# A change to a kernel

A Trainium2 kernel in Tile. Each change is traced through the code before it is run; then its result is given, and at the end why.

## The inputs

The reference program's inputs, by name, type and shape:

~~~text
x: float32 [4, 256, 256]
ctx_1024: float32 [4, 4096, 256]
L0_xattn_Wq1: float32 [256, 512]
L0_xattn_Wk1: float32 [256, 512]
L0_xattn_Wv1: float32 [256, 512]
L0_xattn_Wk2: float32 [256, 512]
L0_xattn_Wv2: float32 [256, 512]
L0_xattn_Wo: float32 [512, 256]
L0_xattn_bo: float32 [256]
L0_attn_ln_w: float32 [256]
L0_attn_ln_b: float32 [256]
L0_attn_r_w1: float32 [256, 128]
L0_attn_r_b1: float32 [128]
L0_attn_r_w2: float32 [128, 1]
L0_attn_r_b2: float32 [1]
L0_attn_Wq: float32 [256, 256]
L0_attn_bq: float32 [256]
L0_attn_Wk: float32 [256, 256]
L0_attn_bk: float32 [256]
L0_attn_Wv: float32 [256, 256]
L0_attn_bv: float32 [256]
L0_attn_Wo: float32 [256, 256]
L0_attn_bo: float32 [256]
L0_attn_in_w: float32 [256, 1024]
L0_attn_conv_w: float32 [512, 4]
L0_attn_conv_b: float32 [512]
L0_attn_xproj_w: float32 [512, 48]
L0_attn_dt_w: float32 [16, 512]
L0_attn_dt_b: float32 [512]
L0_attn_A_log: float32 [512, 16]
L0_attn_Dp: float32 [512]
L0_attn_out_w: float32 [512, 256]
L0_ffn_router_w: float32 [8, 256]
L0_ffn_w_gate: float32 [8, 512, 256]
L0_ffn_w_up: float32 [8, 512, 256]
L0_ffn_w_down: float32 [8, 256, 512]
~~~

## The kernel

This version passes the check below. Parts that the changes do not touch are left out, as marked.

~~~python
from contextlib import ExitStack
import concourse.bass as bass
import concourse.tile as tile
from concourse import mybir
from concourse.masks import make_identity
from concourse._compat import with_exitstack
F32 = mybir.dt.float32
AF = mybir.ActivationFunctionType
ALU = mybir.AluOpType
AX = mybir.AxisListType
PSUM = bass.MemoryType.PSUM
P = 128
B, T, D = 4, 256, 256
S = 4096
NT = B * T // P
KD = D // P
H, HD = 8, 64
INNER = H * HD
NKEY = S + T
AH, AHD = 16, 16
KTOP = T // 4
NBOT = T - KTOP
DIN, DS, DC, DTR = 512, 16, 4, 16
NDT = DIN // P
NSS = B * NBOT
E, HID = 8, 512
# ... lines 27 to 29 left out
def bc(ap, axis, n):
    ap = ap.unsqueeze(axis)
    shape = list(ap.shape)
    shape[axis] = n
    return ap.to_broadcast(shape)
@with_exitstack
def perceiver_layer(ctx: ExitStack, tc: tile.TileContext, a: dict, out: bass.AP):
    nc = tc.nc
    const = ctx.enter_context(tc.tile_pool(name="const", bufs=1))
    resid = ctx.enter_context(tc.tile_pool(name="resid", bufs=1))
    small = ctx.enter_context(tc.tile_pool(name="small", bufs=2))
# ... lines 41 to 47 stand in the diff
    ones = const.tile([P, P], F32, name="ones")
    nc.gpsimd.memset(ones, 1.0)
# ... lines 50 to 53 left out
    def row_bc(name):
        t = const.tile([P, D], F32, name=f"{name}_bc")
# ... lines 56 to 117 left out
            st = small.tile([P, 6], F32, name="st")
# ... lines 119 to 137 left out
    def scaled(dst, src, rs, nm):
        for t in range(src.shape[1]):
            nc.scalar.activation(
                dst[:, t, :], src[:, t, :], AF.Identity, bias=nm[:, t : t + 1],
                scale=rs[:, t : t + 1],
# ... lines 143 to 147 left out
    def bank(name):
        return ps_m.tile([P, 512], F32, tag="m", name=name)
    def router(b, st):
# ... lines 151 to 155 left out
        one = small.tile([P, 2], F32, name="one")
# ... lines 157 to 162 left out
        ps = bank("psxn")
# ... lines 164 to 183 left out
        ps = bank("psh")
# ... lines 185 to 190 left out
        ps = bank("pssc")
# ... lines 192 to 216 left out
        ps = bank("psn")
# ... lines 218 to 223 left out
        nc.vector.scalar_tensor_tensor(
            out=pos, in0=ps[:, 0:2], scalar=float(NBOT), in1=low, op0=ALU.add, op1=ALU.subtract
        )
        nc.vector.tensor_tensor(pos, pos, top, ALU.mult)
        nc.vector.tensor_tensor(pos, pos, low, ALU.add)
        perm = bg.tile([P, 2, T], F32, tag="r0", name="perm")
        nc.vector.tensor_tensor(
            perm, bc(cs["posid"], 1, 2), bc(pos, 2, T), ALU.is_equal
        )
        yield 3.0, 0
        ua = st["ua"] = bg.tile([P, KD, T], F32, tag="ua", name="ua")
        ps = bank("psg")
        for c in range(KD):
            for h in range(2):
                nc.tensor.matmul(
                    ps[:, c * T : (c + 1) * T], xn2[:, h, c * P : (c + 1) * P], perm[:, h, :],
                    start=(h == 0), stop=(h == 1),
                )
        for c in range(KD):
            nc.scalar.activation(
                ua[:, c, :], ps[:, c * T : (c + 1) * T], AF.Identity,
                bias=cs["ln_b"][:, c : c + 1], scale=cs["ln_w"][:, c : c + 1],
            )
        permT = st["permT"] = bg.tile([P, 2, T], F32, tag="permT", name="permT")
        ps = bank("pspt")
        for q in range(2):
            for h in range(2):
                nc.tensor.transpose(
                    ps[:, q * T + h * P : q * T + (h + 1) * P],
                    perm[:, h, q * P : (q + 1) * P], ident,
# ... lines 254 to 263 stand in the diff
            yield 2.0, 0
        ua, dsort = st["ua"], st["dsort"]
        yield 3.0, 0
        qk = bg.tile([P, 2, KD, KTOP], F32, tag="r4", name="qk")
        ps = bank("psqk")
        for i, wt in enumerate((awq, awk)):
            for m in range(KD):
                for c in range(KD):
                    nc.tensor.matmul(
                        ps[:, (i * KD + m) * KTOP : (i * KD + m + 1) * KTOP],
                        wt[:, c, m * P : (m + 1) * P], ua[:, c, NBOT:],
                        start=(c == 0), stop=(c == KD - 1),
                    )
        for i, (bias, s) in enumerate(((cs["bqs"], AHD ** -0.5), (cs["bk"], 1.0))):
            for m in range(KD):
                nc.scalar.activation(
                    qk[:, i, m, :], ps[:, (i * KD + m) * KTOP : (i * KD + m + 1) * KTOP],
                    AF.Identity, bias=bias[:, m : m + 1], scale=s,
# ... lines 282 to 285 left out
        for m in range(KD):
            t = bg.tile([P, 8, KTOP], F32, tag=f"r{2 + m}", name=f"kbd{m}")
            nc.gpsimd.tensor_tensor(
                t, bc(qk[:, 1, m, :], 1, 8), bc(cs["hmask"], 2, KTOP), ALU.mult
# ... lines 290 to 293 left out
        ps = bank("psva")
# ... lines 295 to 308 left out
        ps = bank("psas")
# ... lines 310 to 324 left out
        ps = bank("psat")
# ... lines 326 to 332 left out
        ps = bank("psao")
        for m in range(KD):
            r = slice(m * KTOP, (m + 1) * KTOP)
# ... lines 336 to 341 left out
        nc.vector.tensor_tensor(
            oa, ps[:, : HH * AHD].rearrange("p (h d) -> p h d", d=AHD), bc(sm, 2, AHD), ALU.mult
# ... lines 344 to 346 left out
        ps = bank("psoT")
        nc.tensor.transpose(ps[:, :P], oa.rearrange("p h d -> p (h d)"), ident)
# ... lines 349 to 354 left out
        ps = bank("psad")
        for c in range(KD):
            nc.tensor.matmul(
                ps[P - KTOP :, :D], oaT[:, c, :], awo[:, c, :],
                start=(c == 0), stop=(c == KD - 1),
            )
        nc.vector.tensor_tensor(
            dsort[P - KTOP :, 1, :], ps[P - KTOP :, :D], cs["abo"][P - KTOP :, :], ALU.add
        )
# ... lines 364 to 370 stand in the diff
        zs = st["zs"] = bg.tile([P, NDT, NBOT], F32, tag="zs", name="zs")
        delta = st["delta"] = bg.tile([P, NDT, NBOT], F32, tag="delta", name="delta")
        def in_w(m):
            t = bg.tile(
                [P, 2, KD, P], F32, tag="ws" if m < 3 else "y", name="in_w",
# ... lines 376 to 382 stand in the diff
                    ],
                )
            return t
        def conv(m, xi):
            w, y = cs["conv_w"], xc[:, m, :]
            nc.gpsimd.tensor_scalar(
                out=y, in0=xi[:, 0:NBOT], scalar1=w[:, m, 0:1],
                scalar2=cs["conv_b"][:, m : m + 1], op0=ALU.mult, op1=ALU.add,
            )
            for j in range(1, DC):
                t = bg.tile([P, NBOT], F32, tag="r5", name="tap")
                nc.gpsimd.tensor_scalar(
                    out=t, in0=xi[:, j : j + NBOT], scalar1=w[:, m, j : j + 1], scalar2=None,
                    op0=ALU.mult,
                )
                nc.gpsimd.tensor_tensor(y, y, t, ALU.add)
# ... lines 399 to 404 left out
        for m in range(NDT):
            if m:
                yield 3.0, 0
            if m == 1:
                st["dt_w"] = stream(a["dt_w"], [DTR, DIN], "dt_w")
            ps = bank("psin")
# ... lines 411 to 426 left out
        ps = bank("pspr")
# ... lines 428 to 455 left out
        nc.scalar.activation(ev, ev, AF.Exp, scale=-1.0)
# ... lines 457 to 465 left out
    def ssm_scan(b, st):
        SG = 2
        xc, delta, y = st["xc"], st["delta"], st["y"]
        das, dbs, bbs, cbs = {}, {}, {}, {}
        def load(k, o):
            if k < K:
                t = bg.tile(
                    [P, SG, NBOT], F32, tag=("bb", "cb")[o], name=("bb", "cb")[o], bufs=2
                )
                nc.sync.dma_start(
                    out=t, in_=st["bcd"][o, SG * k : SG * (k + 1), :].partition_broadcast(P)
                )
                (bbs, cbs)[o][k] = t
        def make(i):
# ... lines 480 to 483 left out
            for j in range(2):
# ... lines 485 to 488 left out
                for s in range(SG):
                    nc.scalar.activation(
                        da[:, s, :], delta[:, m, :], AF.Exp,
                        scale=cs["amat"][:, m, SG * k + s : SG * k + s + 1],
                    )
                db = dbs[k, m] = bg.tile([P, SG, NBOT], F32, tag=tags[1][j], name="db")
                nc.gpsimd.tensor_tensor(db, bbs[k], bc(xc[:, m, :], 1, SG), ALU.mult)
        def scan(k, m):
            da, db = das[k, m], dbs[k, m]
# ... lines 498 to 502 left out
        def output(k, m):
            db = dbs[k, m]
# ... lines 505 to 507 left out
        K = DS // SG
# ... lines 509 to 515 left out
        for i in range(2 * K):
# ... lines 517 to 522 left out
            if h:
                load(k + 1, 1)
                load(k + 2, 0)
            make(i + 2)
    def ssm_scan_late(b, st):
        SG = 4
        K = DS // SG
        pool = late["pool"]
        xc, delta, y = st["xc"], st["delta"], st["y"]
        das, spread = {}, {}
        def load(k):
            if k < K:
                for o, name in enumerate(("bbl", "cbl")):
                    t = spread[k, o] = pool.tile([P, SG, NBOT], F32, tag=name, name=name, bufs=2)
                    nc.scalar.dma_start(
                        out=t,
                        in_=st["bcd"][o, SG * k : SG * (k + 1), :].partition_broadcast(P),
                    )
        def decay(i):
            k, m = divmod(i, NDT)
            if k < K:
                das[i] = pool.tile([P, SG, NBOT], F32, tag="dal", name="da", bufs=2)
                for s in range(SG):
                    nc.scalar.activation(
                        das[i][:, s, :], delta[:, m, :], AF.Exp,
                        scale=cs["amat"][:, m, SG * k + s : SG * k + s + 1],
# ... lines 549 to 560 stand in the diff
                    out=db[:, s, :], data0=das[i][:, s, :], data1=db[:, s, :],
# ... lines 562 to 583 stand in the diff
        for q, n in ((0, P), (1, NBOT - P)):
            for m in range(NDT):
                nc.tensor.matmul(
                    ps[:n, q * D : (q + 1) * D], zs[:, m, q * P : q * P + n],
                    ow[m // 2][:, m % 2, :], start=(m == 0), stop=(m == NDT - 1),
                )
            nc.scalar.copy(dsort[:n, q, :], ps[:n, q * D : (q + 1) * D])
        yield 2.5, 0.7
        ps = bank("psback")
        for h in range(2):
            for q in range(2):
                nc.tensor.matmul(
                    ps[:, h * D : (h + 1) * D], permT[:, q, h * P : (h + 1) * P],
# ... lines 597 to 599 left out
        nc.vector.tensor_tensor(xb, xb, ps, ALU.add)
    done = set()
    late = {}
    def routed(b):
        st = {}
# ... lines 605 to 607 left out
        start(attention(b, st))
        front = ssm_front(b, st)
# ... lines 610 to 615 stand in the diff
        done.add(b)
    now = [0.0]
    active = []
    def start(g):
        active.append([g, now[0], 0.0])
    def start_first(g):
        active.insert(0, [g, now[0], 0.0])
    def slot(budget):
        for item in list(active):
            if item[1] <= now[0] and item[2] <= budget:
                budget -= item[2]
                step(item)
    def step(item):
# ... lines 629 to 631 left out
        else:
            item[1:] = now[0] + r[0], r[1]
    QK = NKEY // 4
# ... lines 635 to 642 stand in the diff
    with ExitStack() as s1:
        ctp = s1.enter_context(tc.tile_pool(name="xctx", bufs=4))
        wk = s1.enter_context(tc.tile_pool(name="xwk", bufs=2))
        ps_s = s1.enter_context(tc.tile_pool(name="ps_s", bufs=1, space=PSUM))
        def load_weights(G, names, tag, bufs):
            hp = G % NHP
            t = wk.tile([P, len(names), KD, P], F32, tag=tag, name=tag, bufs=bufs)
            for i, name in enumerate(names):
                nc.sync.dma_start(
                    out=t[:, i],
                    in_=a[name].rearrange("(c p) m -> p c m", p=P)[:, :, hp * P : (hp + 1) * P],
# ... lines 654 to 660 stand in the diff
            t = ctp.tile([P, KD, CK], F32, tag="ctx", name="ctx")
            nc.sync.dma_start(
                out=t,
# ... lines 664 to 670 stand in the diff
                in_=a["x"][b].rearrange("(h p) d -> p h d", p=P),
            )
        bo_bc = row_bc("xbo")
# ... lines 674 to 683 stand in the diff
            xb = x_sb[:, 2 * b : 2 * b + 2, :]
            mv = moments(xb)
# ... lines 686 to 688 left out
            nc.gpsimd.tensor_tensor(xb, xb, bc(bo_bc, 1, 2), ALU.add)
            yield
        def turn_x(b):
            x1Ts[b] = wk.tile([P, KD, T], F32, tag="x1T", name="x1T", bufs=1)
            ps = bank("psx1")
            for c in range(KD):
                for h in range(2):
                    nc.tensor.transpose(
                        ps[:, c * T + h * P : c * T + (h + 1) * P],
# ... lines 698 to 706 stand in the diff
                kts[G][:, :, k0 : k0 + n].rearrange("p q (k i) -> p q k i", i=32),
                ps.rearrange("p (k q i) -> p q k i", q=4, i=32),
            )
        def k_chunk(G, g):
            b = G // NHP
            if G not in kts:
                kts[G] = wk.tile([P, 4, QK], F32, tag="kt", name="kt")
            ct = load_ctx(b, g)
            ps = ps_m.tile([P, 512], F32, tag="m", name="psk")
            for c in range(KD):
                nc.tensor.matmul(
                    ps, wqk[G][:, 0, c, :], ct[:, c, :],
# ... lines 719 to 721 left out
        def k_self(G):
            x1T = x1Ts[G // NHP]
# ... lines 724 to 738 stand in the diff
            v = wk.tile([P, n, P], F32, tag=f"v{n}", name="v", bufs=NCH if g < NCH else 1)
            ps = ps_m.tile([P, 512], F32, tag="m", name="psv")
            if g < NCH:
                ct = load_ctx(b, g)
            for i in range(n):
                for c in range(KD):
# ... lines 745 to 748 left out
                    nc.tensor.matmul(
                        ps[:, i * P : (i + 1) * P], lhsT, wv[G][:, w, c, :],
# ... lines 751 to 753 left out
                v.rearrange("p k d -> p (k d)"), ps[:, : n * P]
            )
# ... lines 756 to 770 stand in the diff
                wk.tile([P, QK], F32, tag=f"sp{j}", name=f"sp{j}") for j in range(2)
# ... lines 772 to 796 stand in the diff
            if n % 32 == 0:
                lss[b] = fin.tile([P, NHP, 8, 2], F32, tag="ls", name="ls", bufs=2)
            for j in range(2):
                nc.scalar.activation(
                    sps[n][j], sps[n][j], AF.Exp, bias=nbs[n][:, j : j + 1],
                    accum_out=lss[b][:, hp, s, j : j + 1],
                )
        def turn(n, j):
            m, i = divmod(n, 4)
            if i == 0:
                pts[m, j] = wk.tile([P, 4, QK], F32, tag=f"pt{j}", name=f"pt{j}", bufs=1)
            nc.vector.transpose(pts[m, j][:, i, :], sps[n][j])
        def values(m, j0, j1):
            if j0 == 0:
# ... lines 811 to 820 stand in the diff
                G, half = divmod(m, 2)
                b, hp = divmod(G, NHP)
                if half == 0:
                    aos[b, hp] = fin.tile([P, T], F32, tag="ao", name="ao", bufs=NHP + 1)
                nc.scalar.copy(aos[b, hp][:, half * P : (half + 1) * P], pos[m])
                if m % 8 == 7:
                    start_first(finish_batch(b))
        def finish_batch(b):
            yield 1.0, 0.5
            ps = bank("psl")
            nc.tensor.matmul(
                ps[:32, :64], dm, lss[b].rearrange("p h s j -> p (h s j)"),
                start=True, stop=True,
            )
            rl = fin.tile([32, NHP, 8, 2], F32, tag="rl", name="rl")
            nc.vector.reciprocal(rl.rearrange("p h s j -> p (h s j)"), ps[:32, :64])
            def spread(hp):
                dg = fin.tile([32, 2, 8, 32], F32, tag="x1", name="dg")
                nc.vector.tensor_tensor(
                    dg, bc(rl[:, hp].rearrange("p s j -> p j s"), 3, 32),
                    bc(bc(dm[:32, :], 1, 8), 1, 2), ALU.mult,
# ... lines 842 to 844 left out
            for hp in range(NHP):
                yield 1.5, 0.5
                ps = bank("psr")
                for j in range(2):
                    nc.tensor.matmul(
                        ps[j * HD : (j + 1) * HD, :T], ones[:32, :HD],
# ... lines 851 to 865 left out
            nc.vector.tensor_tensor(xb, xb, ps, ALU.add)
            start(routed(b))
        with tc.manual_schedule():
# ... lines 869 to 877 left out
            wv[0] = load_v(0)
            N = 8 * NG
            for n in range(N + 2):
                G, s = divmod(n, 8)
                new, old = n < N, 1 <= n <= N
                pieces, took = [], 1.75
                if s == 5 and G + 1 < NG:
                    wv[G + 1] = load_v(G + 1)
                if s % 4 == 1:
                    m, took = n // 4 - 1, 1.95
                    if m >= 0:
                        pieces = [
                            lambda i=i: values(m, i, min(i + 9, NJ)) for i in range(0, NJ, 9)
                        ]
                elif 2 <= s <= 4 and G < NG:
                    pieces = [
                        lambda g=g: v_chunk(G, g) for g in range(3 * s - 6, 3 * s - 3)
                    ]
# ... lines 896 to 901 stand in the diff
                        7: [lambda: k_self(G + 1)]
                        + [lambda g=g: k_chunk(G + 1, g) for g in range(6, 8)],
                    }[s]
                def piece(i):
                    if i < len(pieces):
                        pieces[i]()
                        now[0] += took
                if new:
                    scores(n)
                    now[0] += 2.1
                if old:
                    exps(n - 1)
# ... lines 914 to 944 stand in the diff
                        turn(n - 1, 0)
                        turn(n - 1, 1)
# ... lines 947 to 954 left out
    with ExitStack() as s4, tc.manual_schedule():
# ... lines 956 to 964 stand in the diff
        late["pool"] = s4.enter_context(tc.tile_pool(name="late", bufs=1))
        def load_expert(e):
            ts = []
            for name, n, m in (("gateT", KD, HID), ("upT", KD, HID), ("downT", NHC, D)):
                t = fw.tile([P, n, m], F32, tag=name, name=name)
                view = a[name].rearrange("e (c p) m -> p e c m", p=P)
                if isinstance(e, int):
                    nc.sync.dma_start(out=t, in_=view[:, e])
                else:
                    nc.sync.dma_start(
                        out=bc(t, 1, 1), in_=view[:, bass.ds(e, 1)]
                    )
                ts.append(t)
            return ts
# ... lines 979 to 985 left out
        def ranks(lg, n, name):
            rk = fp.tile([P, n, E], F32, name=f"rk{name}")
            gt = fp.tile([P, n, E, E], F32, name=f"gt{name}")
            eq = fp.tile([P, n, E, E], F32, name=f"eq{name}")
            other, own = bc(lg, 2, E), bc(lg, 3, E)
            nc.vector.tensor_tensor(gt, other, own, ALU.is_gt)
            nc.vector.tensor_tensor(eq, other, own, ALU.is_equal)
            nc.vector.tensor_tensor(eq, eq, bc(before, 1, n), ALU.mult)
            nc.vector.tensor_tensor(gt, gt, eq, ALU.add)
            nc.vector.tensor_reduce(out=rk, in_=gt, axis=AX.X, op=ALU.add)
            return rk
        def weights_of(lg, rk, n, name):
            comb = fp.tile([P, n, E], F32, name=f"comb{name}")
            two = fp.tile([P, n, E], F32, name=f"two{name}")
# ... lines 1000 to 1003 left out
            nc.vector.tensor_reduce(out=mx, in_=lg, axis=AX.X, op=ALU.max)
            nc.vector.tensor_tensor(comb, lg, bc(mx, 2, E), ALU.subtract)
            nc.scalar.activation(comb, comb, AF.Exp)
            nc.vector.tensor_tensor(comb, comb, two, ALU.mult)
            sm = fp.tile([P, n], F32, name=f"fsm{name}")
            nc.vector.tensor_reduce(out=sm, in_=comb, axis=AX.X, op=ALU.add)
            nc.vector.reciprocal(sm, sm)
            nc.vector.tensor_scalar_mul(sm, sm, 0.5)
            nc.vector.tensor_tensor(comb, comb, bc(sm, 2, E), ALU.mult)
            return comb, two
# ... lines 1014 to 1020 stand in the diff
                            ps[:, (2 * c + j) * P : (2 * c + j + 1) * P],
                            x4[:, t + j, c * P : (c + 1) * P], ident,
                        )
                nc.scalar.copy(
                    x4T[:, :, t * P : (t + 2) * P], ps.rearrange("p (c i) -> p c i", c=KD)
                )
# ... lines 1027 to 1033 stand in the diff
                        ps[:, t * E : (t + 1) * E], x4T[:, c, t * P : (t + 1) * P],
                        routerT[:, c, :], start=(c == 0), stop=(c == KD - 1),
                    )
            nc.vector.tensor_copy(lg.rearrange("p t e -> p (t e)"), ps[:, : n * E])
            return lg
        def gated(pg, pu, out, n):
            sg = fk.tile([P, 512], F32, name="sg")
            nc.scalar.activation(sg[:, :n], pg[:, :n], AF.Tanh, scale=0.5)
            nc.vector.scalar_tensor_tensor(
                out=sg[:, :n], in0=sg[:, :n], scalar=1.0, in1=pg[:, :n],
# ... lines 1044 to 1049 stand in the diff
            layernorm(x4[:, :4, :], x_sb[:, :4, :])
            yield 1.0
# ... lines 1052 to 1054 left out
            x4d = dram.tile([n * P, D], F32, name="x4d", bufs=1)
# ... lines 1056 to 1063 left out
            yield 2.0
            prev = fp.tile([P, n + 1, E], F32, name="prev")
# ... lines 1066 to 1072 stand in the diff
            )
            nc.tensor.matmul(
# ... lines 1075 to 1078 left out
            full = fp.tile([P, E, n], F32, name="full")
            nblk = fp.tile([P, E], F32, name="nblk")
            nc.vector.tensor_tensor(full, bc(num, 2, n), bc(i128, 1, E), ALU.is_gt)
            nc.vector.tensor_reduce(out=nblk, in_=full, axis=AX.X, op=ALU.add)
            bb = fp.tile([P, E, E], F32, name="bbe")
            sb = fp.tile([P, E], F32, name="sbe")
            nc.vector.tensor_tensor(bb, before, bc(nblk, 1, E), ALU.mult)
            nc.vector.tensor_reduce(out=sb, in_=bb, axis=AX.X, op=ALU.add)
            end = fp.tile([P, E], F32, name="ende")
            nc.vector.tensor_tensor(end, sb, nblk, ALU.add)
            past = fp.tile([1, NB, E], F32, name="past")
            nc.vector.tensor_tensor(
                past, bc(end[:1], 1, NB), bc(iblk[:1], 2, E), ALU.is_le
            )
            eb = fp.tile([1, NB], F32, name="eb")
            nc.vector.tensor_reduce(out=eb, in_=past, axis=AX.X, op=ALU.add)
            ebi = fp.tile([1, NB], I32, name="ebi")
            nc.vector.tensor_scalar(
                out=ebi, in0=eb, scalar1=float(E - 1), scalar2=None, op0=ALU.min
            )
            weights = {}
            def load(j):
                if j < NB:
                    e = nc.values_load(
                        ebi[0:1, j : j + 1], engines=[mybir.EngineType.SP],
                        min_val=0, max_val=E - 1,
                    )
                    weights[j] = load_expert(e)
# ... lines 1107 to 1109 left out
            slot = fp.tile([P, n, E], F32, name="slot")
# ... lines 1111 to 1117 left out
            for dst, src in ((sl, slot), (wt, comb)):
                for k in range(2):
                    nc.vector.scalar_tensor_tensor(
                        out=mine[:, k], in0=rk, scalar=float(k), in1=src,
                        op0=ALU.is_equal, op1=ALU.mult,
                    )
                nc.vector.tensor_reduce(out=dst, in_=mine, axis=AX.X, op=ALU.add)
# ... lines 1125 to 1127 left out
            over = fp.tile([P, 2 * n, NB - 1], F32, name="over")
            nc.vector.tensor_tensor(
                over, bc(slf, 2, NB - 1), bc(e128[:, 1:], 1, 2 * n), ALU.is_ge
            )
            blk = fp.tile([P, 2 * n], F32, name="blk")
            nc.vector.tensor_reduce(out=blk, in_=over, axis=AX.X, op=ALU.add)
            place = fp.tile([P, 2 * n], F32, name="place")
            nc.vector.scalar_tensor_tensor(
                out=place, in0=blk, scalar=-float(P), in1=slf, op0=ALU.mult, op1=ALU.add
            )
            inb = fp.tile([P, 2, n, NB], F32, name="inb")
            nc.vector.tensor_tensor(
                inb.rearrange("p k t j -> p (k t) j"), bc(blk, 2, NB), bc(iblk, 1, 2 * n),
                ALU.is_equal,
            )
            nc.vector.tensor_tensor(inb, inb, bc(bc(tokids, 1, 2), 3, NB), ALU.mult)
            at = fp.tile([P, 2 * n, P], F32, name="at")
            nc.vector.tensor_tensor(
# ... lines 1146 to 1152 stand in the diff
                    start=(i == 0), stop=(i == 2 * n - 1),
                )
            tok = fp.tile([P, NB], I32, name="tok")
            nc.vector.tensor_copy(tok, ps[:, :NB])
            yield 2.0
            ys = dram.tile([NB * P, D], F32, name="ysd", bufs=1)
            xgs, xTs, hs = {}, {}, {}
            def gather(j):
                if j < NB:
                    xgs[j] = fp.tile([P, D], F32, tag="xg", name="xg", bufs=4)
                    nc.gpsimd.indirect_dma_start(
                        out=xgs[j], out_offset=None, in_=x4d,
                        in_offset=bass.IndirectOffsetOnAxis(ap=tok[:, j : j + 1], axis=0),
                    )
# ... lines 1167 to 1180 stand in the diff
                            ps[:, m * P : (m + 1) * P],
# ... lines 1182 to 1218 stand in the diff
            gs = {}
            for i in range(2 * n + 2):
                if i < 2 * n:
                    t, k = divmod(i, 2)
                    g = gs[i] = fp.tile([P, D], F32, tag="yg", name="yg", bufs=4)
                    nc.gpsimd.indirect_dma_start(
                        out=g, out_offset=None, in_=ys,
                        in_offset=bass.IndirectOffsetOnAxis(
                            ap=sli[:, k * n + t : k * n + t + 1], axis=0
                        ),
                    )
                if i >= 2:
                    t, k = divmod(i - 2, 2)
                    nc.vector.scalar_tensor_tensor(
                        out=x_sb[:, t, :], in0=gs[i - 2], scalar=wt[:, k, t : t + 1],
                        in1=x_sb[:, t, :], op0=ALU.mult, op1=ALU.add,
# ... lines 1235 to 1238 left out
        routerT = fp.tile([P, KD, E], F32, name="routerT_sb")
        nc.sync.dma_start(out=routerT, in_=a["routerT"].rearrange("(c p) m -> p c m", p=P))
        before = fp.tile([P, E, E], F32, name="before")
        nc.gpsimd.memset(before, 1.0)
        nc.gpsimd.affine_select(
            out=before, in_=before, compare_op=ALU.is_gt, fill=0.0, base=0,
            pattern=[[1, E], [-1, E]], channel_multiplier=0,
        )
        iblk = iota("iblk", [NB], [[1, NB]])
        i128 = iota("i128", [NG6], [[P, NG6]])
        e128 = iota("e128", [NB], [[P, NB]])
        tokids = fp.tile([P, NG6], F32, name="tokids")
        nc.gpsimd.iota(
            tokids, pattern=[[P, NG6]], base=0, channel_multiplier=1,
# ... lines 1253 to 1266 stand in the diff
                for n0 in range(0, nt * P, 512):
# ... lines 1268 to 1274 stand in the diff
                                    pp[:, :n], wt[:, c, m * P : (m + 1) * P],
                                    x4T[:, c, n0 : n0 + n], start=(c == 0), stop=(c == KD - 1),
                                )
                        sg = fk.tile([P, 512], F32, name="sg")
                        gated(pg, pu, hT[:, m, n0 : n0 + n], n)
                        yield n * 0.0067
# ... lines 1281 to 1287 stand in the diff
                            start=(m == 0), stop=(m == NHC - 1),
                        )
                    nc.vector.scalar_tensor_tensor(
                        out=x_sb[:, t0 + t, :], in0=pd[:, :D], scalar=comb[:, t, e : e + 1],
                        in1=x_sb[:, t0 + t, :], op0=ALU.mult, op1=ALU.add,
                    )
                    if e == E - 1:
                        nc.sync.dma_start(out=outr[:, t0 + t, :], in_=x_sb[:, t0 + t, :])
                    yield 1.72
        for took in ordered():
            now[0] += took
            slot(5.0)
        while B - 1 not in done:
            now[0] += 1.0
            slot(5.0)
        for took in experts(NT - 2, 2):
            now[0] += took
            slot(5.0)
        while active:
            now[0] += 1.0
            slot(5.0)
def _layout(i):
    x, f = "L0_xattn_", "L0_attn_"
    r = {
        "x": i["x"],
        "ctxT": i["ctx_1024"].transpose(0, 2, 1),
        "wq1": i[x + "Wq1"], "wk1": i[x + "Wk1"], "wv1": i[x + "Wv1"],
        "wk2": i[x + "Wk2"], "wv2": i[x + "Wv2"], "xwo": i[x + "Wo"], "xbo": i[x + "bo"],
# ... lines 1316 to 1343 left out
~~~

## The check

Each version is built for the chip and then run in the instruction-level simulator with its race detector on. The run must end, and the outputs must be finite and agree with the reference within bounds. A version can fail by a data race, a semaphore race, a deadlock, NaN or inf, wrong values, a read of memory that it has not written, or a refusal by the build. The simulator fills memory that was never written with NaN and refuses most reads of bytes that still belong to an earlier tile. Tile gives a tile its slot at its first write; tiles of one tag take their slots in the order in which the code first writes them, while other ready work may be reordered; a deadlock over slots is found when the kernel is built.

## Change 1, to the kernel above

~~~diff
--- before.py
+++ after.py
@@ -41,7 +41,7 @@
     bg = ctx.enter_context(tc.tile_pool(name="bg", bufs=1))
     dram = ctx.enter_context(tc.tile_pool(name="dram", bufs=2, space=bass.MemoryType.DRAM))
     fin = ctx.enter_context(tc.tile_pool(name="fin", bufs=1))
-    ps_m = ctx.enter_context(tc.tile_pool(name="ps_m", bufs=2, space=PSUM))
+    ps_m = ctx.enter_context(tc.tile_pool(name="ps_m", bufs=3, space=PSUM))
     x_sb = resid.tile([P, NT, D], F32, name="x_sb")
     ident = const.tile([P, P], F32, name="ident")
     make_identity(nc, ident)
@@ -254,10 +254,12 @@
                 )
         nc.scalar.copy(permT.rearrange("p q t -> p (q t)"), ps)
         st["dsort"] = bg.tile([P, 2, D], F32, tag="dsort", name="dsort")
+    def queue():
+        return nc.scalar if late else nc.sync
     def attention(b, st):
         def weight(name):
             t = bg.tile([P, KD, D], F32, tag="wa", name=name, bufs=2)
-            nc.sync.dma_start(out=t, in_=a[name].rearrange("(c p) m -> p c m", p=P))
+            queue().dma_start(out=t, in_=a[name].rearrange("(c p) m -> p c m", p=P))
             return t
         awq, awk = weight("awq"), weight("awk")
         while "ua" not in st:
@@ -364,7 +366,7 @@
         st["attended"] = True
     def stream(view, shape, name):
         t = bg.tile(shape, F32, tag="ws", name=name, bufs=3)
-        nc.sync.dma_start(out=t, in_=view)
+        queue().dma_start(out=t, in_=view)
         return t
     def ssm_front(b, st):
         xc = st["xc"] = bg.tile([P, NDT, NBOT], F32, tag="xc", name="xc")
@@ -376,7 +378,7 @@
                 bufs=3 if m < 3 else 1,
             )
             for j in range(2):
-                nc.sync.dma_start(
+                queue().dma_start(
                     out=t[:, j],
                     in_=a["in_w"].rearrange("(c p) (j m i) -> p c j m i", p=P, j=2, i=P)[
                         :, :, j, m, :
@@ -549,12 +551,17 @@
                     )
         load(0)
         load(1)
+        yps = st["yps"] = late["psum"].tile([P, 2, 512], F32, name="yps")
+        zero = pool.tile([P, SG, NBOT], F32, tag="dbl", name="zero", bufs=2)[:, :2]
+        nc.gpsimd.memset(zero, 0.0)
+        for i in range(2):
+            nc.tensor.matmul(yps[:, i, : 2 * NBOT], ident, zero.rearrange("p s t -> p (s t)"), start=True, stop=False)
         decay(0)
         yield 2.0, 0
         for i in range(K * NDT):
             k, m = divmod(i, NDT)
             decay(i + 1)
-            db = pool.tile([P, SG, NBOT], F32, tag="dbl", name="db", bufs=1)
+            db = pool.tile([P, SG, NBOT], F32, tag="dbl", name="db", bufs=2)
             nc.vector.tensor_tensor(db, spread[k, 0], bc(xc[:, m, :], 1, SG), ALU.mult)
             for s in range(SG):
                 nc.vector.tensor_tensor_scan(
@@ -562,22 +569,23 @@
                     initial=0.0, op0=ALU.mult, op1=ALU.add,
                 )
             nc.vector.tensor_tensor(db, db, spread[k, 1], ALU.mult)
-            nc.vector.tensor_tensor(db[:, :2], db[:, :2], db[:, 2:], ALU.add)
-            nc.vector.tensor_tensor(db[:, 0], db[:, 0], db[:, 1], ALU.add)
-            nc.vector.tensor_tensor(y[:, m, :], y[:, m, :], db[:, 0], ALU.add)
+            for s in range(SG):
+                nc.tensor.matmul(
+                    yps[:, m // 2, (m % 2) * NBOT : (m % 2 + 1) * NBOT], ident, db[:, s, :],
+                    start=False, stop=(k == K - 1 and m % 2 == 1 and s == SG - 1),
+                )
             if m == NDT - 1:
                 load(k + 2)
-            yield 4.6, 4.5
+            yield 3.9, 3.8
     def ssm_back(b, st):
         zs, y, dsort, permT = st["zs"], st["y"], st["dsort"], st["permT"]
-        ow = [
-            stream(
-                a["out_w"].rearrange("(c p) m -> p c m", p=P)[:, 2 * i : 2 * i + 2, :],
-                [P, 2, D], "out_w",
-            )
-            for i in range(2)
-        ]
-        yield 5.0, 1.0
+        ow = st["ow"]
+        if "yps" in st:
+            for i in range(2):
+                v = y[:, 2 * i : 2 * i + 2, :].rearrange("p m t -> p (m t)")
+                nc.vector.tensor_tensor(v, v, st["yps"][:, i, : 2 * NBOT], ALU.add)
+        else:
+            yield 5.0, 1.0
         nc.vector.tensor_tensor(zs, zs, y, ALU.mult)
         yield 2.5, 0
         ps = bank("pssd")
@@ -610,6 +618,13 @@
         next(front)
         yield from router(b, st)
         yield from front
+        st["ow"] = [
+            stream(
+                a["out_w"].rearrange("(c p) m -> p c m", p=P)[:, 2 * i : 2 * i + 2, :],
+                [P, 2, D], "out_w",
+            )
+            for i in range(2)
+        ]
         yield 3.0, 0
         yield from (ssm_scan_late if late else ssm_scan)(b, st)
         yield from ssm_back(b, st)
@@ -635,8 +650,10 @@
     SQ = S // 4
     CK = 512
     NCH = S // CK
-    OFF = 149
-    PIECES = ((0, 363), (363, 875), (875, QK))
+    SU = (0, 2 * 512 + 512 - (QK - SQ))
+    SC = (0, 3 * 512)
+    SX = (2 * 512, SU[1])
+    SM = 2 * 512 + 128
     NHP = H // 2
     NG = B * NHP
     NJ = QK // 32
@@ -654,7 +671,9 @@
                 )
             return t
         def load_qk(G):
-            return load_weights(G, ("wk2", "wk1", "wq1"), "wqk", 2)
+            return load_weights(G, ("wk2",), "wk2", 2)
+        def load_self(G):
+            return load_weights(G, ("wk1", "wq1"), "wself", 1)
         def load_v(G):
             return load_weights(G, ("wv2", "wv1"), "wv", 1)
         def load_ctx(b, g):
@@ -664,7 +683,7 @@
                 in_=a["ctxT"][b].rearrange("(c p) k -> p c k", p=P)[:, :, g * CK : (g + 1) * CK],
             )
             return t
-        wqk, wv = {0: load_qk(0)}, {}
+        wqk, wself, wv = {0: load_qk(0)}, {0: load_self(0)}, {}
         for b in range(B):
             nc.scalar.dma_start(
                 out=x_sb[:, 2 * b : 2 * b + 2, :],
@@ -674,10 +693,19 @@
         wo = fin.tile([P, NHC, D], F32, name="xwo_sb")
         nc.scalar.dma_start(out=wo, in_=a["xwo"].rearrange("(c p) m -> p c m", p=P))
         load_consts()
-        dm = fin.tile([P, 32], F32, name="dm")
+        same = fin.tile([P, 4, 32], F32, name="same")
+        dm = same[:, 0, :]
         nc.vector.tensor_reduce(
             out=dm, in_=ident.rearrange("p (c i) -> p i c", c=4), axis=AX.X, op=ALU.add
         )
+        for q in range(1, 4):
+            nc.vector.tensor_copy(same[:, q, :], dm)
+        quarter = fin.tile([P, 4, 2], F32, name="quarter")
+        nc.vector.tensor_reduce(
+            out=quarter[:, :, 0], in_=ident.rearrange("p (c i) -> p c i", c=4), axis=AX.X,
+            op=ALU.add,
+        )
+        nc.vector.tensor_copy(quarter[:, :, 1], quarter[:, :, 0])
         x1Ts, x1s = {}, {}
         def norm(b):
             x1s[b] = fin.tile([P, 2, D], F32, tag="x1", name="x1")
@@ -698,9 +726,12 @@
                         x1s[b][:, h, c * P : (c + 1) * P], ident,
                     )
             nc.scalar.copy(x1Ts[b].rearrange("p c t -> p (c t)"), ps)
-        su = [ps_s.tile([P, 3 * 512], F32, name=f"su{j}") for j in range(2)]
+        su = ps_s.tile([P, 5 * 512], F32, name="su")
+        qzs = [fin.tile([P, 2, T], F32, name=f"qz{i}") for i in range(2)]
+        for t in qzs:
+            nc.gpsimd.memset(t, 0.0)
         kts, qTs, vts, sps, nbs, pts, pos, aos, lss = ({} for _ in range(9))
-        m2s, nms = {}, {}
+        mqs, nms = {}, {}
         def keys_out(G, k0, ps):
             n = ps.shape[1] // 4
             nc.scalar.copy(
@@ -724,15 +755,17 @@
             if G not in kts:
                 kts[G] = wk.tile([P, 4, QK], F32, tag="kt", name="kt")
             ps = ps_m.tile([P, 512], F32, tag="m", name="psks")
-            for i, w in ((0, 1), (1, 2)):
+            for i in range(2):
                 for c in range(KD):
                     nc.tensor.matmul(
-                        ps[:, i * T : (i + 1) * T], wqk[G][:, w, c, :], x1T[:, c, :],
+                        ps[:, i * T : (i + 1) * T], wself[G][:, i, c, :], x1T[:, c, :],
                         start=(c == 0), stop=(c == KD - 1),
                     )
             keys_out(G, SQ, ps[:, :T])
-            qTs[G] = wk.tile([P, T], F32, tag="qT", name="qT")
-            nc.scalar.activation(qTs[G], ps[:, T:], AF.Copy, scale=HD ** -0.5)
+            qTs[G] = qzs[G % 2]
+            for j in range(2):
+                r = slice(j * HD, (j + 1) * HD)
+                nc.scalar.activation(qTs[G][r, j, :], ps[r, T:], AF.Copy, scale=HD ** -0.5)
         def v_chunk(G, g):
             b = G // NHP
             n = 4 if g < NCH else 2
@@ -756,15 +789,23 @@
             vts[G, g] = v
         def scores(n):
             G, s = divmod(n, 8)
-            for lo, hi in PIECES:
+            qT, kt = qTs[G], kts[G]
+            for lo in range(0, SQ, 512):
                 for q in range(4):
                     for j in range(2):
                         r = slice(j * HD, (j + 1) * HD)
                         nc.tensor.matmul(
-                            su[j][q * 32 : (q + 1) * 32, OFF + lo : OFF + hi],
-                            qTs[G][r, s * 32 : (s + 1) * 32], kts[G][r, q, lo:hi],
+                            su[q * 32 : (q + 1) * 32, SC[j] + lo : SC[j] + lo + 512],
+                            qT[r, j, s * 32 : (s + 1) * 32], kt[r, q, lo : lo + 512],
                             start=True, stop=True,
                         )
+            for j in range(2):
+                for q in range(4):
+                    nc.tensor.matmul(
+                        su[q * 32 : (q + 1) * 32, SX[j] : SX[j] + QK - SQ],
+                        qT[:, j, s * 32 : (s + 1) * 32], kt[:, q, SQ:],
+                        start=True, stop=True,
+                    )
         def copy_max(n):
             nms[n] = wk.tile([P, 2], F32, tag="nm", name="nm")
             sps[n] = [
@@ -772,25 +813,22 @@
             ]
             for j in range(2):
                 nc.vector.tensor_scalar(
-                    out=sps[n][j], in0=su[j][:, OFF : OFF + QK], scalar1=1.0, scalar2=None,
+                    out=sps[n][j], in0=su[:, SU[j] : SU[j] + QK], scalar1=1.0, scalar2=None,
                     op0=ALU.mult, op1=ALU.max, accum_out=nms[n][:, j : j + 1],
                 )
-        def stat_turn(n):
-            st = su[1][:2, OFF + QK : OFF + QK + P]
-            nc.tensor.transpose(st, nms[n], ident)
-            m2s[n] = wk.tile([2, 32], F32, tag="m2", name="m2")
+            mq = mqs[n] = wk.tile([P, 4, 2], F32, tag="mq", name="mq")
+            nc.vector.tensor_tensor(mq, bc(nms[n], 1, 4), quarter, ALU.mult)
+        def stat(n):
+            st = su[:, SM : SM + 8]
+            nc.tensor.matmul(
+                st, same.rearrange("p q i -> p (q i)"),
+                mqs[n].rearrange("p q j -> p (q j)"), start=True, stop=True,
+            )
+            nbs[n] = wk.tile([P, 2], F32, tag="nb", name="nb")
             nc.vector.tensor_reduce(
-                out=m2s[n], in_=st.rearrange("p (q i) -> p i q", q=4), axis=AX.X, op=ALU.max,
+                out=nbs[n], in_=st.rearrange("p (q j) -> p j q", q=4), axis=AX.X, op=ALU.max,
                 negate=True,
             )
-        def stat_back(n):
-            st = su[1][:, OFF + QK + P : OFF + QK + P + 2]
-            for q in range(4):
-                nc.tensor.matmul(
-                    st[q * 32 : (q + 1) * 32, :], m2s[n], ident[:2, :2], start=True, stop=True,
-                )
-            nbs[n] = wk.tile([P, 2], F32, tag="nb", name="nb")
-            nc.vector.tensor_copy(nbs[n], st)
         def exps(n):
             G, s = divmod(n, 8)
             b, hp = divmod(G, NHP)
@@ -811,10 +849,11 @@
                 pos[m] = ps_m.tile([P, P], F32, tag="m", name="po")
             for k in range(j0, j1):
                 for j in range(2):
+                    kk = (k + j * (QK - SQ) // 32) % NJ
                     nc.tensor.matmul(
                         pos[m][j * HD : (j + 1) * HD, :],
                         vts[m // 2, k // 4][:, k % 4, j * HD : (j + 1) * HD],
-                        pts[m, j][:, :, k * 32 : (k + 1) * 32],
+                        pts[m, j][:, :, kk * 32 : (kk + 1) * 32],
                         start=(k == 0), stop=(k == NJ - 1),
                     )
             if j1 == NJ:
@@ -896,6 +935,7 @@
                 elif G + 1 < NG:
                     if s == 0:
                         wqk[G + 1] = load_qk(G + 1)
+                        wself[G + 1] = load_self(G + 1)
                     pieces = {
                         0: [lambda g=g: k_chunk(G + 1, g) for g in range(3)],
                         6: [lambda g=g: k_chunk(G + 1, g) for g in range(3, 6)],
@@ -914,31 +954,27 @@
                 if new:
                     copy_max(n)
                 piece(0)
-                slot(0.5)
                 if s % 4 != 1:
+                    slot(0.5)
                     piece(1)
                     if old:
                         turn(n - 1, 0)
                     if new:
-                        stat_turn(n)
+                        stat(n)
+                        now[0] += 0.3
                     if old:
                         turn(n - 1, 1)
                     slot(0.5)
                     piece(2)
-                    if new:
-                        stat_back(n)
-                        now[0] += 0.4
                     slot(2.9)
                 else:
-                    if new:
-                        stat_turn(n)
                     slot(1.5)
                     piece(1)
+                    if new:
+                        stat(n)
+                        now[0] += 0.3
                     slot(2.8)
                     piece(2)
-                    if new:
-                        stat_back(n)
-                        now[0] += 0.4
                     slot(1.5)
                     piece(3)
                     if old:
@@ -956,9 +992,8 @@
         fp = s4.enter_context(tc.tile_pool(name="ffn", bufs=1))
         fw = s4.enter_context(tc.tile_pool(name="ffw", bufs=3))
         fk = s4.enter_context(tc.tile_pool(name="ffk", bufs=3))
-        ps_g = s4.enter_context(tc.tile_pool(name="ps_g", bufs=2, space=PSUM))
-        ps_u = s4.enter_context(tc.tile_pool(name="ps_u", bufs=2, space=PSUM))
-        ps_d = s4.enter_context(tc.tile_pool(name="ps_d", bufs=2, space=PSUM))
+        ps_g = s4.enter_context(tc.tile_pool(name="ps_g", bufs=3, space=PSUM))
+        late["psum"] = s4.enter_context(tc.tile_pool(name="ps_y", bufs=1, space=PSUM))
         outr = out.rearrange("b (h p) d -> p (b h) d", p=P)
         NG6 = 2 * (B - 1)
         NB = (2 * NG6 * P - E) // P + E
@@ -1014,7 +1049,7 @@
         def turned(x4, n, name):
             x4T = fp.tile([P, KD, n * P], F32, name=f"x4T{name}")
             for t in range(0, n, 2):
-                ps = ps_d.tile([P, 512], F32, tag="d", name="psx4")
+                ps = bank("psx4")
                 for c in range(KD):
                     for j in range(2):
                         nc.tensor.transpose(
@@ -1027,7 +1062,7 @@
             return x4T
         def logits(x4T, n, name):
             lg = fp.tile([P, n, E], F32, name=f"lg{name}")
-            ps = ps_d.tile([P, 512], F32, tag="d", name="pslg")
+            ps = bank("pslg")
             for t in range(n):
                 for c in range(KD):
                     nc.tensor.matmul(
@@ -1044,6 +1079,7 @@
                 op0=ALU.add, op1=ALU.mult,
             )
             nc.vector.tensor_tensor(out, sg[:, :n], pu[:, :n], ALU.mult)
+        first = {}
         def ordered():
             n = NG6
             x4 = fp.tile([P, n, D], F32, name="x4o")
@@ -1066,7 +1102,7 @@
             nc.vector.memset(prev[:, 0, :], 0.0)
             for t in range(n):
                 nc.vector.tensor_tensor(prev[:, t + 1, :], prev[:, t, :], two[:, t, :], ALU.add)
-            ps = ps_d.tile([P, 512], F32, tag="d", name="pscnt")
+            ps = bank("pscnt")
             cnt, num = ps[:, : n * E], ps[:, n * E : (n + 1) * E]
             nc.tensor.matmul(
                 cnt, cs["tri"], two.rearrange("p t e -> p (t e)"), start=True, stop=False
@@ -1146,7 +1182,7 @@
                 at, bc(cs["posid"][:, :P], 1, 2 * n), bc(place, 2, P), ALU.is_equal
             )
             yield 1.0
-            ps = ps_d.tile([P, 512], F32, tag="d", name="pstok")
+            ps = bank("pstok")
             for i in range(2 * n):
                 nc.tensor.matmul(
                     ps[:, :NB], at[:, i, :], inb[:, i // n, i % n, :],
@@ -1167,14 +1203,14 @@
             def turn_block(j):
                 if j < NB:
                     xTs[j] = fk.tile([P, KD, P], F32, name="xTb")
-                    ps = ps_d.tile([P, 512], F32, tag="d", name="psxb")
+                    ps = bank("psxb")
                     for c in range(KD):
                         nc.tensor.transpose(
                             ps[:, c * P : (c + 1) * P], xgs[j][:, c * P : (c + 1) * P], ident
                         )
                     nc.scalar.copy(xTs[j].rearrange("p c i -> p (c i)"), ps[:, : KD * P])
-            def half(j, pool, i, tag):
-                ps = pool.tile([P, 512], F32, tag=tag, name=f"p{tag}b")
+            def half(j, i):
+                ps = ps_g.tile([P, 512], F32, tag="g", name=f"p{i}b")
                 for m in range(NHC):
                     for c in range(KD):
                         nc.tensor.matmul(
@@ -1182,37 +1218,41 @@
                             weights[j][i][:, c, m * P : (m + 1) * P], xTs[j][:, c, :],
                             start=(c == 0), stop=(c == KD - 1),
                         )
+                    if m % 2:
+                        yield 0.9
                 return ps
             def down(j):
                 if j < 0:
                     return
-                ps = ps_d.tile([P, 512], F32, tag="d", name="pdb")
+                ps = bank("pdb")
                 for m in range(NHC):
                     nc.tensor.matmul(
                         ps[:, :D], hs[j][:, m, :], weights[j][2][:, m, :],
                         start=(m == 0), stop=(m == NHC - 1),
                     )
+                    if m == 1:
+                        yield 0.86
                 y = fk.tile([P, D], F32, name="yb")
                 nc.scalar.copy(y, ps[:, :D])
                 nc.sync.dma_start(out=ys[j * P : (j + 1) * P, :], in_=y)
+                yield 0.86
             for j in range(4):
                 gather(j)
             yield 3.0
             turn_block(0)
             for j in range(NB):
-                pg = half(j, ps_g, 0, "g")
-                yield 1.8
-                pu = half(j, ps_u, 1, "u")
+                pg = yield from half(j, 0)
+                pu = yield from half(j, 1)
                 turn_block(j + 1)
                 hs[j] = fk.tile([P, NHC, P], F32, name="hb")
                 gated(pg, pu, hs[j].rearrange("p m i -> p (m i)"), 512)
                 gather(j + 4)
-                yield 2.3
-                down(j - 1)
-                load(j + 2) if j else None
-                yield 1.72
-            down(NB - 1)
-            yield 1.72
+                yield 0.5
+                yield from down(j - 1)
+                if j:
+                    load(j + 2)
+            yield from down(NB - 1)
+            first.update({e: load_expert(e) for e in range(2)})
             start(collect(n, ys, sli, wt))
         def collect(n, ys, sli, wt):
             yield 3.0, 0
@@ -1253,14 +1293,14 @@
             allow_small_or_imprecise_dtypes=True,
         )
         def experts(t0, nt):
-            weights = {0: load_expert(0)}
+            weights = dict(first)
             x4 = fp.tile([P, nt, D], F32, name=f"x4{t0}")
             layernorm(x4, x_sb[:, t0 : t0 + nt, :])
             x4T = turned(x4, nt, t0)
             lg = logits(x4T, nt, t0)
             comb = None
             for e in range(E):
-                if e + 1 < E:
+                if 0 < e < E - 1:
                     weights[e + 1] = load_expert(e + 1)
                 wg_, wu_, wd_ = weights[e]
                 hT = fp.tile([P, NHC, nt * P], F32, tag=f"hT{t0}", name="hTe", bufs=2)
@@ -1268,7 +1308,7 @@
                     n = min(512, nt * P - n0)
                     for m in range(NHC):
                         pg = ps_g.tile([P, 512], F32, tag="g", name="pg")
-                        pu = ps_u.tile([P, 512], F32, tag="u", name="pu")
+                        pu = ps_g.tile([P, 512], F32, tag="g", name="pu")
                         for pp, wt in ((pg, wg_), (pu, wu_)):
                             for c in range(KD):
                                 nc.tensor.matmul(
@@ -1281,7 +1321,7 @@
                 if comb is None:
                     comb, _ = weights_of(lg, ranks(lg, nt, t0), nt, t0)
                 for t in range(nt):
-                    pd = ps_d.tile([P, 512], F32, tag="d", name="pde")
+                    pd = bank("pde")
                     for m in range(NHC):
                         nc.tensor.matmul(
                             pd[:, :D], hT[:, m, t * P : (t + 1) * P], wd_[:, m, :],
~~~

### Trace

**1. Inventory, in diff order.**
- `ps_m` grows from 2 to 3 banks.
- `queue()` sends attention and front weights over `nc.scalar` once `late` is non-empty.
- The late scan gets `yps` (2 banks), a zero seed, `dbl` with 2 slots, and sums by identity matmuls.
- `ssm_back` takes `st["ow"]`, now streamed before the scan (tag `ws`), and adds `yps`.
- Constants become SU, SC, SX, SM. Weight tags split into `wk2` and `wself`. `same`, `dm` and `quarter` are built.
- `su` becomes one 5-bank tile, and `qzs` is zero-padded. `scores`, `copy_max` and `stat` are rewritten, and `values` rotates its index.
- The schedule moves `stat` and the slots.
- The tail has `ps_g` with 3 banks and `ps_y`. `ps_d` and `ps_u` users move to `bank` and `ps_g`. `half` and `down` become generators, and `first` preloads experts.

**2. PSUM total.** First phase: 3 (`ps_m`) + 5 (`su`, 2560 fp32) = 8. Tail: 3 + 3 + 2 (`yps`, `[P, 2, 512]`) = 8. Both fit exactly.

**3. Layout of `su`.** QK = 4352/4 = 1088 and SQ = 1024. SU = (0, 1472), SC = (0, 1536), SX = (1024, 1472), SM = 1152.
- Head 0 score writes: 0..511 and 512..1023, then 1024..1087.
- Head 1 score writes: 1536..2047 and 2048..2559, then 1472..1535.
- `copy_max` reads 0..1087 and 1472..2559, all of it written. The stat columns 1152..1159 touch neither range.

Every matmul stays inside one bank: 0, 1, 3, 4, and bank 2 for the extras.

**4. Do two row tiles write one bank?** Bank 2 now belongs to both heads. The PSUM page of the Trainium skill says that TensorE writes from different row tiles of one tiling mode into one bank × quadrant collide, and queue order alone does not prevent it. The K=64 matmuls use rows 0-63 for banks 0 and 1, and rows 64-127 for banks 3 and 4, so they are disjoint. The extras use `qT[:, j, ...]` and `kt[:, q, SQ:]`, all 128 rows, and `stat` also has K=128. No two different row tiles meet in bank 2.

**5. Is the padded contraction right?** `qzs` is memset to 0 in full. `k_self` writes only `qTs[G][r, j, :]` with r = j*64..j*64+63. For j=0, rows 64..127 are zero, so head 1's keys contribute nothing. The kt columns SQ..1087 are written on all partitions by `keys_out(G, SQ, ps[:, :T])`, n = 64. Buffer G%2: `k_self(G+1)` runs at s=7 of G while `scores` reads the other tile; G+2 comes a whole group later. The tiles are fixed, so ordinary write-after-read tracking covers reuse.

**6. Rotation in `values`.** NJ = 34 and (QK-SQ)//32 = 2. Head 1's stored blocks are 0,1 = self and 2..33 = context 0..31. k=0 gives kk=2 (context 0). k=16 gives 18 (context 16). k=31 gives 33. k=32 gives 0 and k=33 gives 1 (self). Each matches `vts[.., k//4]`. Head 0 is unrotated, and exp sums do not depend on order.

**7. The statistic.** `same[p, 32q+i]` = 1 where p%32 == i. `quarter[p, c, :]` = 1 where p//32 == c. `mq[p, q, j]` = nms[p, j] only in its own quarter. The matmul output at row r, column (q, j) is therefore nms[32q + r%32, j]. The max over q with `negate=True` gives the negative maximum per query on all partitions, as `exps` needs for its bias. The reduce has one PSUM input and an SBUF output, which is legal.

Order: `copy_max(n)` precedes `stat(n)` in both branches, and `exps(n)` comes in the next trip. `stat` writes bank 2 after the read of head 1; this is one tensor, so Tile orders the bank pair.

**8. Weight tags.** `load_qk` now has only index 0, and `k_chunk` uses index 0. `wself` holds wk1, wq1 at i = 0, 1, giving keys then queries. It has one slot: `load_self(G+1)` at s=0 of G, while the reader `k_self(G)` ran at s=7 of G-1. For G=0 the call lies in left-out lines before the loop.

**9. Late accumulation.** For i = 0, 1, `start=True` with a zero operand of 2*192 = 384 columns sets the bits on every column used. Then m=0 → bank 0 columns 0..191, m=1 → 192..383, m=2 and m=3 → bank 1, all with `start=False`. There is no second `start` in either bank, so no partial sum is dropped. The first trip i=0 adds four states. The last, k=3 and m=3, carries `stop`; m=1 stops bank 0. Columns of even m have no stop of their own, but the PSUM page gives the flag no effect, and that stop is the bank's last matmul. `ssm_back` adds `yps[:, i, :384]` to `y[:, 2i:2i+2, :]`, whose flat order (m t) agrees.

Slots of `dbl`: zero, db0, then db1 reuses zero's slot, whose two readers come earlier in the code. The memset covers the half that is read.

**10. Could `ow` held over the scan starve `ws`?** It takes two of three slots until `ssm_back`. If routed(b+1) reached `next(front)` meanwhile, its three `in_w` tiles would block the sync queue. Line 610 is followed at once by the router, whose one-slot `permT` would already cycle with `psback` of b. The passing kernel can only keep batches apart in lines 605 to 607, which are left out. Tags of the early scan are partly unseen. The printed `db` tile carries no `bufs=3`, unlike `ws`. Nothing printed shows a clash.

**11. Banks held across yields.** `down` holds `pdb` over `yield 0.86` while background work calls `bank`. Three slots exist, and formerly `pos[m]` was held in a pool of two beside the same generators, which needed just one. One held bank now leaves two. In `ps_g`, pg and pu take two of three, and `gated` reads both before the next pair finishes. `ps_y` is used once if only batch 3 scans late; its predecessor would have to be done anyway, by step 10.

**12. Queue change.** ACT-issued DMAs wait for slots whose last readers stand earlier in the code, so no cycle forms. They copy fp32 plainly, legal on HWDGE. `late["psum"]` and `late["pool"]` are both set before any generator steps.

**13. Experts.** `ordered` runs to exhaustion, so `first.update` executes with all three `ffw` slots free of future reads. e=0 loads nothing; e=1 loads 2; e=2 loads 3 over expert 0; e=6 loads 7. All eight exist before use. `down(-1)` returns without yielding, and `half` returns its tile through `yield from`.

**14. SBUF.** First phase: wk2 and wself -2048, qT -2048, m2 -256, mq +64, qz +4096, same +384, quarter +32: +224 bytes. Tail: about +4.5 KiB in `fin` and +3072 in `dbl`. Printed tail pools come to about 128 KB against about 129 KB for the first phase's, so the first phase appears to remain the peak, although the full total cannot be formed.

**15. Weighing.** No printed line leads to a fault. The riskiest new access is bank 2 shared by both heads, closed by `qT[:, j, ...], kt[:, q, SQ:]` spanning all rows. Next is the even-m `yps` sum, closed by the zero seed. Remaining doubt is over `ws` held during the scan and SBUF slack. A pass is expected.

Verdict before the run: it passes the check (chance of passing: 84 in 100).

### Result

The version passed the check. It also gave the right result on a Trainium2 chip.

## Why change 1 passed

A near version failed with a data race:

~~~text
PsumBankConflict: PSUM bank conflict (core 0): PE WRITE(su_166) and the earlier PE WRITE(su_166) both use PSUM bank 5, partitions 0-31, and nothing orders them: the earlier instruction is PE instruction #29 and engine PE is only synchronized with PE instructions through #24. PSUM collision: two Tensor Engine matmuls from different row tiles (stationary operands at SBUF partitions 0 and 64, tiling mode 64x32) write the same PSUM bank quadrant (partitions 0-31 and 0-31) without ordering. The PE array runs different row tiles of one tiling mode concurrently; on trn2 this is NRT error 1004 (PSUM_COLLISION) at 4 or more fp32 columns per matmul and silently wrong sums at 1-2 columns.
[cut]
~~~

From that version to this one (the hunks that bear on the fault; 5 others are left out):

~~~diff
--- before.py
+++ after.py
@@ -553,4 +553,8 @@
         load(1)
         yps = st["yps"] = late["psum"].tile([P, 2, 512], F32, name="yps")
+        zero = pool.tile([P, SG, NBOT], F32, tag="dbl", name="zero", bufs=2)[:, :2]
+        nc.gpsimd.memset(zero, 0.0)
+        for i in range(2):
+            nc.tensor.matmul(yps[:, i, : 2 * NBOT], ident, zero.rearrange("p s t -> p (s t)"), start=True, stop=False)
         decay(0)
         yield 2.0, 0
@@ -569,5 +573,5 @@
                 nc.tensor.matmul(
                     yps[:, m // 2, (m % 2) * NBOT : (m % 2 + 1) * NBOT], ident, db[:, s, :],
-                    start=(k == 0 and s == 0), stop=(k == K - 1 and s == SG - 1),
+                    start=False, stop=(k == K - 1 and m % 2 == 1 and s == SG - 1),
                 )
             if m == NDT - 1:
@@ -647,6 +651,8 @@
     CK = 512
     NCH = S // CK
-    SU = (149, 1323)
-    ORDER = ((1, 213, 725), (0, 875, QK), (0, 363, 875), (1, 0, 213), (0, 0, 363), (1, 725, QK))
+    SU = (0, 2 * 512 + 512 - (QK - SQ))
+    SC = (0, 3 * 512)
+    SX = (2 * 512, SU[1])
+    SM = 2 * 512 + 128
     NHP = H // 2
     NG = B * NHP
@@ -720,4 +728,7 @@
             nc.scalar.copy(x1Ts[b].rearrange("p c t -> p (c t)"), ps)
         su = ps_s.tile([P, 5 * 512], F32, name="su")
+        qzs = [fin.tile([P, 2, T], F32, name=f"qz{i}") for i in range(2)]
+        for t in qzs:
+            nc.gpsimd.memset(t, 0.0)
         kts, qTs, vts, sps, nbs, pts, pos, aos, lss = ({} for _ in range(9))
         mqs, nms = {}, {}
@@ -745,13 +756,15 @@
                 kts[G] = wk.tile([P, 4, QK], F32, tag="kt", name="kt")
             ps = ps_m.tile([P, 512], F32, tag="m", name="psks")
-            for i, w in ((0, 1), (1, 2)):
+            for i in range(2):
                 for c in range(KD):
                     nc.tensor.matmul(
-                        ps[:, i * T : (i + 1) * T], wqk[G][:, w, c, :], x1T[:, c, :],
+                        ps[:, i * T : (i + 1) * T], wself[G][:, i, c, :], x1T[:, c, :],
                         start=(c == 0), stop=(c == KD - 1),
                     )
             keys_out(G, SQ, ps[:, :T])
-            qTs[G] = wk.tile([P, T], F32, tag="qT", name="qT")
-            nc.scalar.activation(qTs[G], ps[:, T:], AF.Copy, scale=HD ** -0.5)
+            qTs[G] = qzs[G % 2]
+            for j in range(2):
+                r = slice(j * HD, (j + 1) * HD)
+                nc.scalar.activation(qTs[G][r, j, :], ps[r, T:], AF.Copy, scale=HD ** -0.5)
         def v_chunk(G, g):
             b = G // NHP
@@ -777,23 +790,21 @@
         def scores(n):
             G, s = divmod(n, 8)
-            shared = None
-            for i, (j, lo, hi) in enumerate(ORDER):
-                r = slice(j * HD, (j + 1) * HD)
+            qT, kt = qTs[G], kts[G]
+            for lo in range(0, SQ, 512):
                 for q in range(4):
-                    inst = nc.tensor.matmul(
-                        su[q * 32 : (q + 1) * 32, SU[j] + lo : SU[j] + hi],
-                        qTs[G][r, s * 32 : (s + 1) * 32], kts[G][r, q, lo:hi],
+                    for j in range(2):
+                        r = slice(j * HD, (j + 1) * HD)
+                        nc.tensor.matmul(
+                            su[q * 32 : (q + 1) * 32, SC[j] + lo : SC[j] + lo + 512],
+                            qT[r, j, s * 32 : (s + 1) * 32], kt[r, q, lo : lo + 512],
+                            start=True, stop=True,
+                        )
+            for j in range(2):
+                for q in range(4):
+                    nc.tensor.matmul(
+                        su[q * 32 : (q + 1) * 32, SX[j] : SX[j] + QK - SQ],
+                        qT[:, j, s * 32 : (s + 1) * 32], kt[:, q, SQ:],
                         start=True, stop=True,
                     )
-                    if i == 1:
-                        shared = inst
-                    elif i == 3:
-                        tc.add_manual_dep(
-                            inst.ins, shared.ins.name,
-                            mybir.DependencyInfo(
-                                mybir.DependencyClass.Sync, mybir.DependencyReason.DATA
-                            ),
-                            reason="both heads write the middle bank",
-                        )
         def copy_max(n):
             nms[n] = wk.tile([P, 2], F32, tag="nm", name="nm")
~~~

The easiest place to break was the middle bank of the single tile `su = ps_s.tile([P, 5 * 512], ...)`, which both heads need.

In the near version, `SU = (149, 1323)` put head 0's piece `(0, 875, QK)` at columns 1024..1236 and head 1's piece `(1, 0, 213)` at 1323..1535. Both lie in columns 1024..1535, but they contract over different row tiles. The message names stationary operands at partitions 0 and 64, bank 5 and partitions 0-31. The pair is likely these two pieces at q=0. The `tc.add_manual_dep` call did not yield an order that the checker accepted: PE was "only synchronized with PE instructions through #24". The PSUM page and the message give the same rule: different row tiles of one tiling mode may not write one bank quadrant unordered.

Here 64-row matmuls write only `SC[j] + lo`, banks 0 and 1 for head 0, 3 and 4 for head 1. The middle bank receives `qT[:, j, ...]` against `kt[:, q, SQ:]`, all 128 rows, and the zeros in `qzs` remove the other head. The starting kernel gave each head its own three-bank `su{j}`.

The near version's `start=(k == 0 and s == 0)` would also, by the PSUM page, clear the neighbouring m's bits (not run). The zero seed with `start=False` avoids that.

The trace in hindsight. The forecast was right. Step 4 decided it, with step 5 showing that the padded contraction is correct; step 9 closed the accumulation flags.

Recounted: head 1 is read at 1472..2559, 1088 columns; block 16 rotates to 18 and 33 to 1; the first-phase SBUF growth is 224 bytes.

Step 10 rested on left-out lines and on a guess about what keeps batches apart; step 8 left the call for G=0 open, and step 14 formed no full total. The pass settles that this build has space, and that holding `ow` over the scan causes no deadlock here. It does not show which unseen line keeps batches apart. The correct chip run is separate evidence for the values.

To carry over. When two heads' scores are packed into one PSUM tile, list for each bank and quadrant the SBUF start partitions and row count of every matmul that writes it, and check that no two different row tiles of one tiling mode share one unordered. Where accumulation groups share a bank and quadrant, also check that no later `start=True` falls between a neighbour's partial sums.
